# A change to a kernel

A Trainium2 kernel in raw Bass. Each change is traced through the code before it is run; then its result is given, and at the end why.

## The inputs

The reference program's inputs, by name, type and shape:

~~~text
x: float32 [50000, 128]
src: int32 [50000]
dst: int32 [50000]
edge_type_3: int32 [50000]
edge_type_8: int32 [50000]
L0_gnn_Wq: float32 [256, 128]
L0_gnn_bq: float32 [256]
L0_gnn_Wk: float32 [256, 128]
L0_gnn_bk: float32 [256]
L0_gnn_Wv: float32 [256, 128]
L0_gnn_bv: float32 [256]
L0_gnn_edge_emb: float32 [3, 256]
L0_gnn_Wo: float32 [128, 256]
L0_gnn_bo: float32 [128]
L1_gnn_weight: float32 [8, 128, 128]
L1_gnn_self_loop_weight: float32 [128, 128]
L1_gnn_bias: float32 [128]
~~~

## The kernel

This version passes the check below. Parts that the changes do not touch are left out, as marked.

~~~python
import concourse.bass as bass
from concourse import mybir
from contextlib import ExitStack
F32 = mybir.dt.float32
I32 = mybir.dt.int32
ALU = mybir.AluOpType
ACT = mybir.ActivationFunctionType
AX = mybir.AxisListType
P = 128
D = 128
H = 8
DH = 32
# ... lines 13 to 15 left out
T3 = 3
R = 8
J = 4
BF16 = mybir.dt.bfloat16
NT = 7
NB = -(-E // (P * J))
COLS = NB * J
ROWS = NB * P * J
EG = 4
G = P // EG
TOK = EG * H
NN = ROWS // (P * NT)
SPLIT = 3
EPS = 1e-5
SCALE = float(DH) ** -0.5
def is_past(b, k):
    return not isinstance(b, int) or b >= k
def exists(b, n=NB):
    return not isinstance(b, int) or 0 <= b < n
def counts(eng, *values):
    return [v if isinstance(v, int) else eng.to_reg(v) for v in values]
def build(nc, x, src, dst, et3, et8, wqT, bqR, wkT, bkR, wvT, bvR, embT, woT, bo, wrel, wself, bias1, out):
# ... lines 38 to 42 left out
    with ctx:
        def sb(name, shape, dt=F32):
            return ctx.enter_context(nc.sbuf_tensor(name, shape, dt))
        def sem(name):
            return ctx.enter_context(nc.semaphore(name))
        ident = sb("ident", [P, P])
# ... lines 49 to 55 left out
        part_no = sb("part_no", [P, 1], I32)
        part_f = sb("part_f", [P, 1])
        minus_half = sb("minus_half", [P, 2 * NT])
        zeros = sb("zeros", [P, D])
        wq = sb("wq", [P, HID])
# ... lines 61 to 79 stand in the diff
        b_self = sb("b_self", [P, D])
        raw = sb("raw", [P, 4, COLS], I32)
# ... lines 82 to 88 left out
        g_idx = sb("g_idx", [P, 2 * J], I32)
# ... lines 90 to 94 left out
        hg = sb("hg", [P, 2 * J, D])
        hTs = sb("hTs", [P, J * P])
        hTd = sb("hTd", [P, J * P])
# ... lines 98 to 104 left out
        ex = sb("ex", [P, G, H])
        den = sb("den", [P, G])
# ... lines 107 to 116 stand in the diff
        edge_p2 = sb("edge_p2", [P, 3 * J], BF16)
        same = sb("same", [P, J, P])
        same_b = sb("same_b", [P, J, P])
        earlier = sb("earlier", [P, J, P])
        count = sb("count", [P, J])
        moved = sb("moved", [P, J])
# ... lines 123 to 129 stand in the diff
        def pb(name, shape):
            return ctx.enter_context(nc.psum_tensor(name, shape, F32))
        psum = pb("psum", [P, 8 * 512])
        ps_a = psum[:, 0:1024]
        ps_b = psum[:, 1024:2048]
# ... lines 135 to 140 stand in the diff
            return psum[:, 2048 + 1024 * v:2048 + 1024 * v + NT * P].rearrange("p (k d) -> p k d", d=D)
        loaded = sem("loaded")
        pads_ready = sem("pads_ready")
        const_pool = sem("const_pool")
# ... lines 145 to 147 left out
        x1_set = sem("x1_set")
# ... lines 149 to 155 stand in the diff
        hTd_ready = sem("hTd_ready")
        q_psum = sem("q_psum")
        k_psum = sem("k_psum")
# ... lines 159 to 162 left out
        v_ready = sem("v_ready")
        s_psum = sem("s_psum")
        soft = sem("soft")
# ... lines 166 to 174 stand in the diff
        same_ready = sem("same_ready")
# ... lines 176 to 180 left out
        sidx_ready = sem("sidx_ready")
        o_psum = sem("o_psum")
        o_ready = sem("o_ready")
        sum_psum = sem("sum_psum")
        sum_ready = sem("sum_ready")
# ... lines 186 to 223 left out
        sum2 = sem("sum2")
# ... lines 225 to 239 left out
        r_same = [same, same_b]
# ... lines 241 to 255 stand in the diff
            def node_rows(t, n):
                return t[bass.ds(n * (P * NT), P * NT), :].rearrange("(p k) d -> p k d", k=NT)
            sp.wait_ge(pads_ready, 1)
            sp.dma_start(x1[N:N + P, :], zeros[:]).then_inc(x1_set, 16)
            sp.dma_start(x1[N + P:ROWS, :], zeros[0:ROWS - N - P, :]).then_inc(x1_set, 16)
# ... lines 261 to 292 left out
            with sp.Fori(4, NN - 7, 4) as n:
                for u in range(4):
# ... lines 295 to 312 stand in the diff
                    if is_past(n, 4):
                        sp.wait_ge(second.h, free)
                    sp.dma_start(n_x[u], node_rows(x1, n)).then_inc(second.loaded[u], 16)
# ... lines 316 to 356 left out
        def _(pool):
# ... lines 358 to 386 left out
            nc.gpsimd.memset(flat(a_blk), 0.0).then_inc(blocks_zero, 1)
            def gather(b, slots):
# ... lines 389 to 401 stand in the diff
                if is_past(b, 1) or j > 0:
                    pool.wait_ge(added, before)
                nc.gpsimd.indirect_dma_start(
# ... lines 405 to 436 stand in the diff
                nc.gpsimd.indirect_dma_start(
                    hg[:, J * u + j, :], None, h2,
                    bass.IndirectOffsetOnAxis(ap=g_idx[:, J * u + j:J * u + j + 1], axis=0)
                ).then_inc(gathered2[u], 16)
            def gather2_may_start(b, u):
                now, before = counts(pool, b + 1, b - 1)
                pool.wait_ge(const_pool, CONSTS)
                pool.wait_ge(g2idx, now)
                if is_past(b, 2):
                    pool.wait_ge(rT_psum, before)
            def scatter2(b, u, j):
                before, = counts(pool, 16 * (J * b + j))
                pool.wait_ge(const_pool, CONSTS)
                if is_past(b, 1) or j > 0:
                    pool.wait_ge(added2, before)
                nc.gpsimd.indirect_dma_start(
                    agg, bass.IndirectOffsetOnAxis(ap=r_idx[u][:, j:j + 1], axis=0),
                    r_sum[u][:, j, :], None, compute_op=ALU.add).then_inc(added2, 16)
            def body2(b, u):
# ... lines 456 to 484 stand in the diff
            def then(ins):
                prep_n[0] += 1
                ins.then_inc(prep, 1)
                dve.wait_ge(prep, prep_n[0])
# ... lines 489 to 534 left out
            for s in range(2):
# ... lines 536 to 543 left out
                nc.vector.tensor_copy(parts[:, :, 2 * J:3 * J], by_batch(raw[:, 2 + s, :]))
# ... lines 545 to 557 stand in the diff
                last = full
                for n in (1, 2):
                    then(nc.vector.tensor_tensor(rest, last, part, ALU.subtract))
                    then(nc.vector.tensor_copy(part, rest))
# ... lines 562 to 580 stand in the diff
                sv = ps_a[:].rearrange("p (n e) -> p n e", e=EG)
# ... lines 582 to 584 left out
                nc.vector.tensor_tensor(ov, sv, own, ALU.mult).then_inc(soft, 1)
            def softmax(b):
# ... lines 587 to 589 left out
                dve.wait_ge(soft, 8 * b + 1)
                nc.vector.tensor_reduce(sc[:].rearrange("p g h -> p (g h)"), ov, AX.X, ALU.add).then_inc(soft, 1)
                dve.wait_ge(soft, 8 * b + 2)
                nc.vector.tensor_reduce(mx[:], sc[:], AX.X, ALU.max).then_inc(soft, 1)
                dve.wait_ge(soft, 8 * b + 3)
# ... lines 595 to 600 stand in the diff
                nc.vector.reciprocal(rden[:], den[:]).then_inc(soft, 1)
                dve.wait_ge(soft, 8 * b + 6)
                nc.vector.tensor_tensor(pr[:], ex[:], rden[:].unsqueeze(2).to_broadcast([P, G, H]), ALU.mult
                                        ).then_inc(soft, 1)
                dve.wait_ge(soft, 8 * b + 7)
                nc.vector.tensor_tensor(av, pr[:].rearrange("p g h -> p (g h)").unsqueeze(2).to_broadcast([P, G * H, EG]),
                                        own, ALU.mult).then_inc(soft, 1)
            def turn_values(b):
                dve.wait_ge(v_ready, b + 1)
                if is_past(b, 1):
                    dve.wait_ge(m_psum, b)
# ... lines 612 to 621 stand in the diff
                    dve.wait_ge(key_kept, b)
                nc.vector.tensor_copy(edge_p[:], src_parts[:, bass.ds(b, 1), :].rearrange("p b j -> p (b j)")
                                      ).then_inc(parts_ready, 1)
                nc.vector.tensor_copy(edge_f[:], src_tab[:, bass.ds(b, 1), :].rearrange("p b j -> p (b j)")
                                      ).then_inc(edge_ready, 1)
            def repeats(b):
                dve.wait_ge(edge_ready, b + 1)
                dve.wait_ge(rows_psum, b + 1)
                if is_past(b, 1):
                    dve.wait_ge(sum_psum, b)
                nc.vector.tensor_tensor(same[:], ps_a[:, 0:512].rearrange("p (j e) -> p j e", j=J),
                                        edge_f[:, 0:J].unsqueeze(2).to_broadcast([P, J, P]), ALU.is_equal
# ... lines 634 to 640 stand in the diff
                                        ).then_inc(earlier_ready, 1)
                dve.wait_ge(earlier_ready, b + 1)
                nc.vector.tensor_reduce(count[:], earlier[:], AX.X, ALU.add).then_inc(count_ready, 1)
                dve.wait_ge(count_ready, b + 1)
                nc.vector.scalar_tensor_tensor(moved[:], count[:], 0.0, edge_f[:, J:2 * J], ALU.is_gt, ALU.mult
                                               ).then_inc(moved_ready, 1)
                dve.wait_ge(moved_ready, b + 1)
                nc.vector.tensor_tensor(s_keys[:, bass.ds(b, 1), :].rearrange("p b j -> p (b j)"), moved[:],
                                        edge_f[:, 0:J], ALU.add).then_inc(key_kept, 1)
            def scatter_rows(b):
                dve.wait_ge(key_kept, b + 1)
                if is_past(b, 1):
                    dve.wait_ge(added, 16 * J * b)
# ... lines 654 to 680 stand in the diff
                if is_past(n, 2):
                    dve.wait_ge(nself_out[v], n * 8 - 8 * v)
                nc.vector.tensor_tensor(n_out[v], n_self_ps(v), b_self[:].unsqueeze(1).to_broadcast([P, NT, D]),
                                        ALU.add).then_inc(nself, 1)
# ... lines 685 to 796 left out
        def _(act):
            act.wait_ge(pads_ready, 1)
            whole = E // COLS
            for i, t in enumerate((src, dst, et3, et8)):
                full = t[0:whole * COLS].rearrange("(p c) -> p c", c=COLS)
                act.dma_start(raw[0:112, i, :], full[0:112, :]).then_inc(loaded, 16)
                act.dma_start(raw[112:whole, i, :], full[112:whole, :]).then_inc(loaded, 16)
                act.dma_start(raw[whole:whole + 1, i, 0:E - whole * COLS],
                              t[whole * COLS:E].rearrange("(a c) -> a c", a=1)).then_inc(loaded, 16)
            act.dma_start(wq[:], wqT).then_inc(loaded, 16)
# ... lines 807 to 814 stand in the diff
            for n, b in enumerate((bqR, bkR, bvR)):
                act.dma_start(b_in[:, n, :], b).then_inc(loaded, 16)
# ... lines 817 to 830 left out
            def tile_sums(b):
# ... lines 832 to 864 stand in the diff
                    act.wait_ge(vT_ready, b)
                nc.scalar.copy(by_group(v_tok), by_head(ps_c[:])).then_inc(v_ready, 1)
            def edge_out(b):
# ... lines 868 to 897 stand in the diff
            def node_body(n, u):
# ... lines 899 to 914 left out
            def rel_turned(b, u):
# ... lines 916 to 918 left out
                nc.scalar.copy(r_T[u][:], ps_d[:]).then_inc(rT_ready, 1)
            def rel_sums(b, u):
# ... lines 921 to 927 stand in the diff
                if exists(b + 1):
# ... lines 929 to 938 left out
        def _(pe):
# ... lines 940 to 962 stand in the diff
                    for h in range(4 * half, 4 * half + 4):
                        for s in range(4):
# ... lines 965 to 976 stand in the diff
                    pe.wait_ge(v_ready, b)
                projection(ps_c, 0, wq, lambda j: hTs[:, P * j:P * (j + 1)], q_psum)
            def values(b):
                turned = hTd[:].rearrange("d (j n c e) -> d c n j e", j=J, c=4, e=EG)
# ... lines 981 to 992 stand in the diff
                    last = nc.tensor.matmul(ps_a[TOK * c:TOK * (c + 1), P * (g // 4):P * (g // 4 + 1)],
                                            q_tok[:, TOK * g:TOK * (g + 1)],
                                            k_blk[:, g].rearrange("p j t -> p (j t)"), start=True, stop=True)
                last.then_inc(s_psum, 1)
# ... lines 997 to 1003 stand in the diff
                    last = nc.tensor.matmul(ps_b[DH * j:DH * (j + 1), P * g8:P * (g8 + 1)],
                                            vT[:, TOK * n:TOK * (n + 1)],
                                            a_blk[:, n].rearrange("p c t -> p (c t)"), start=True, stop=True)
                last.then_inc(m_psum, 1)
            def key_rows(dest, parts, j):
                for k in range(2):
                    last = nc.tensor.matmul(dest, parts[:, J * k + j:J * k + j + 1].to_broadcast([P, P]), ident_b[:],
                                            start=(k == 0), stop=(k == 1))
# ... lines 1012 to 1019 stand in the diff
                    key_rows(ps_a[:, P * j:P * (j + 1)], edge_p, j)
                    last = nc.tensor.matmul(ps_a[:, 512 + P * j:512 + P * (j + 1)],
                                            edge_p[:, 2 * J + j:2 * J + j + 1].to_broadcast([P, P]), ident_b[:],
# ... lines 1023 to 1068 stand in the diff
            def node_body(n, u):
                v = u % 2
                if exists(n, NN):
# ... lines 1072 to 1074 left out
                    for k in range(NT):
                        last = nc.tensor.transpose(n_T_ps(v)[:, P * k:P * (k + 1)], n_h[v][:, k, :], ident[:])
                    last.then_inc(nT_psum, 1)
                if exists(n - 1, NN):
# ... lines 1079 to 1081 left out
                    for k in range(NT):
                        last = nc.tensor.matmul(n_self_ps(1 - v)[:, k, :], n_T[1 - v][:, P * k:P * (k + 1)], w_self[:],
# ... lines 1084 to 1091 left out
            def rel_turn(b, u):
# ... lines 1093 to 1095 left out
                for j in range(J):
                    last = nc.tensor.transpose(ps_d[:, P * j:P * (j + 1)], hg[:, J * u + j, :], ident[:])
# ... lines 1098 to 1145 left out
def kernel(**inputs):
# ... lines 1147 to 1150 left out
    def turned(name):
        return np.ascontiguousarray(np.asarray(inputs[name]).T)
# ... lines 1153 to 1158 stand in the diff
        "x": plain("x"), "src": plain("src"), "dst": plain("dst"),
        "et3": plain("edge_type_3"), "et8": plain("edge_type_8"),
# ... lines 1161 to 1167 stand in the diff
    aps = {k: nc.dram_tensor(f"in_{k}", a.shape, mb.dt.from_np(a.dtype), kind="ExternalInput").ap()
           for k, a in given.items()}
# ... lines 1170 to 1173 left out
~~~

## The check

Each version is built for the chip and then run in the instruction-level simulator with its race detector on. The run must end, and the outputs must be finite and agree with the reference within bounds. A version can fail by a data race, a semaphore race, a deadlock, NaN or inf, wrong values, a read of memory that it has not written, or a refusal by the build. The simulator fills memory that was never written with NaN and refuses most reads of bytes that still belong to an earlier tile.

## Change 1, to the kernel above

~~~diff
--- before.py
+++ after.py
@@ -61,19 +61,22 @@
         wk = sb("wk", [P, HID])
         wv = sb("wv", [P, HID])
         wo = sb("wo", [P, 2, D])
-        emb = sb("emb", [P, 2, SPLIT * T3])
+        wo_strips = sb("wo_strips", [P, H, D])
+        emb = sb("emb", [P, 2, P])
         BR = SPLIT * 4
         b_in = sb("b_in", [BR, 3, 2 * P])
         b_rows = sb("b_rows", [BR, 3, 2 * P], BF16)
         head_cols = sb("head_cols", [BR, 4, P], BF16)
         head_no = sb("head_no", [P, 4, P], I32)
         TR = SPLIT * T3
-        bo3 = sb("bo3", [TR, D])
-        type_f = sb("type_f", [TR, 1, D])
-        type_out = sb("type_out", [TR, 1, D], BF16)
-        split_part = sb("split_part", [BR, 3, 2 * P], BF16)
-        split_rest = sb("split_rest", [BR, 3, 2 * P])
-        split_mask = sb("split_mask", [BR, SPLIT + 1])
+        bo_rows = sb("bo_rows", [P, D])
+        type_f = sb("type_f", [P, 1, D])
+        type_out = sb("type_out", [P, 1, D], BF16)
+        split_part = sb("split_part", [P, 3, 2 * P], BF16)
+        split_rest = sb("split_rest", [P, 3, 2 * P])
+        split_mask = sb("split_mask", [P, SPLIT + 1])
+        row_of_strip = sb("row_of_strip", [P, 1])
+        row_bits = sb("row_bits", [P, 1], I32)
         type_of_row = sb("type_of_row", [P, 1])
         w_rel = sb("w_rel", [P, R, D])
         w_self = sb("w_self", [P, D])
@@ -107,10 +110,11 @@
         rden = sb("rden", [P, G])
         pr = sb("pr", [P, G, H])
         a_tok = sb("a_tok", [P, G * TOK])
+        a_turned = sb("a_turned", [P, G, TOK])
         a_blk = sb("a_blk", [P, G, 4, TOK])
         vT = sb("vT", [P, G * TOK])
         m_strip = sb("m_strip", [P, H, P])
-        m_dense = sb("m_dense", [P, 2, J, P])
+        summed_b = sb("summed_b", [P, J, D])
         edge_f = sb("edge_f", [P, 3 * J])
         edge_f2 = sb("edge_f2", [P, 3 * J])
         edge_p = sb("edge_p", [P, 3 * J], BF16)
@@ -123,7 +127,7 @@
         s_keys = sb("s_keys", [P, NB, J])
         s_idx = sb("s_idx", [P, J], I32)
         s_idx_b = sb("s_idx_b", [P, J], I32)
-        type_hot = sb("type_hot", [TR, J * P], BF16)
+        type_hot = sb("type_hot", [P, J * P], BF16)
         out_e = sb("out_e", [P, J, D])
         summed = sb("summed", [P, J, D])
         out_b = sb("out_b", [P, J, D])
@@ -135,6 +139,7 @@
         ps_c = psum[:, 2048:3072]
         ps_d = psum[:, 3072:3584]
         ps_e = psum[:, 3584:4096]
+        ps_o = psum[:, 2048:4096].rearrange("p (j w) -> p j w", j=J)[:, :, 0:P]
         def n_T_ps(v):
             return psum[:, 1024 * v:1024 * v + NT * P]
         def n_self_ps(v):
@@ -149,7 +154,8 @@
         prep = sem("prep")
         block = ctx.enter_context(nc.Block())
         gidx_ready = sem("gidx_ready")
-        gathered = sem("gathered")
+        gathered_s = sem("gathered_s")
+        gathered_d = sem("gathered_d")
         hT_psum_s = sem("hT_psum_s")
         hT_psum_d = sem("hT_psum_d")
         hTs_ready = sem("hTs_ready")
@@ -166,9 +172,9 @@
         ex_ready = sem("ex_ready")
         vT_ready = sem("vT_ready")
         aT_ready = sem("aT_ready")
+        a_blocked = sem("a_blocked")
         m_psum = sem("m_psum")
         m_ready = sem("m_ready")
-        m_moved = sem("m_moved")
         edge_ready = sem("edge_ready")
         parts_ready = sem("parts_ready")
         rows_psum = sem("rows_psum")
@@ -241,15 +247,15 @@
         r_sel = [out_e, out_b]
         r_idx = [s_idx, s_idx_b]
         r_key = [mx[:, 0:J], den[:, 0:J]]
-        r_sum = [summed[:], m_dense[:, 0]]
+        r_sum = [summed, summed_b]
         r_picked = [own_sc, a_tok, q_tok, v_tok]
         f_x = [piece(big[0], J * u, J) for u in range(2)]
         f_agg = [piece(big[0], J * (2 + u), J) for u in range(2)]
         f_out = [piece(big[1], J * u, J) for u in range(2)]
         TAIL = (N - (NN - 1) * P * NT) // NT
         TAIL_ROWS = N - (NN - 1) * P * NT - TAIL * NT
-        LOADS = 24
-        PREP_STEPS = 35
+        LOADS = 28
+        PREP_STEPS = 37
         CONSTS = 8
         @block.sync
         def _(sp):
@@ -295,18 +301,6 @@
                     first_body(n + u, u)
             for n in range(NN - 4, NN + 2):
                 first_body(n, n % 4)
-            def move_messages(b):
-                now, = counts(sp, b + 1)
-                if is_past(b, 1):
-                    sp.wait_ge(o_psum, b)
-                sp.wait_ge(m_ready, now)
-                for j in range(J):
-                    for q in range(4):
-                        sp.dma_start(m_dense[DH * q:DH * (q + 1), :, j, :],
-                                     m_strip[DH * j:DH * (j + 1), q::4, :]).then_inc(m_moved, 16)
-            move_messages(0)
-            with sp.Fori(1, NB) as b:
-                move_messages(b)
             def node_body(n, u):
                 free, normal, summed_up = counts(sp, NT * (n - 3), NT * (n - 1), n - 3)
                 if exists(n, NN):
@@ -389,13 +383,19 @@
                 for s in slots:
                     nc.gpsimd.indirect_dma_start(
                         hg[:, s, :], None, h1,
-                        bass.IndirectOffsetOnAxis(ap=g_idx[:, s:s + 1], axis=0)).then_inc(gathered, 16)
-            def gather_may_start(b):
+                        bass.IndirectOffsetOnAxis(ap=g_idx[:, s:s + 1], axis=0)
+                    ).then_inc(gathered_s if s < J else gathered_d, 16)
+            def targets_may_be_gathered(b):
                 now, before = counts(pool, b + 1, b)
                 pool.wait_ge(const_pool, CONSTS)
                 pool.wait_ge(gidx_ready, now)
                 if is_past(b, 1):
                     pool.wait_ge(hT_psum_d, before)
+            def sources_may_be_gathered(b):
+                before, = counts(pool, b)
+                pool.wait_ge(const_pool, CONSTS)
+                if is_past(b, 1):
+                    pool.wait_ge(hT_psum_s, before)
             def scatter(b, j):
                 before, = counts(pool, 16 * (J * b + j))
                 pool.wait_ge(const_pool, CONSTS)
@@ -405,32 +405,38 @@
                     x1, bass.IndirectOffsetOnAxis(ap=s_idx[:, j:j + 1], axis=0),
                     summed[:, j, :], None, compute_op=ALU.add).then_inc(added, 16)
             def body(i):
-                add, fetch = exists(i - 3), exists(i + 2)
+                add, fetch = exists(i - 2), exists(i + 2)
+                if fetch:
+                    targets_may_be_gathered(i + 2)
+                    gather(i + 2, (J, J + 1))
                 if add:
-                    pool.wait_ge(sum_ready, i - 2)
-                    pool.wait_ge(sidx_ready, i - 2)
-                    scatter(i - 3, 0)
-                    scatter(i - 3, 1)
+                    pool.wait_ge(sum_ready, i - 1)
+                    pool.wait_ge(sidx_ready, i - 1)
+                    scatter(i - 2, 0)
                 if fetch:
-                    gather_may_start(i + 2)
+                    gather(i + 2, (J + 2, J + 3))
+                if add:
+                    scatter(i - 2, 1)
+                if fetch:
+                    sources_may_be_gathered(i + 2)
                     gather(i + 2, (0, 1))
                 if add:
-                    scatter(i - 3, 2)
+                    scatter(i - 2, 2)
                 if fetch:
                     gather(i + 2, (2, 3))
                 if add:
-                    scatter(i - 3, 3)
-                if fetch:
-                    gather(i + 2, (4, 5, 6, 7))
+                    scatter(i - 2, 3)
             for b in range(2):
-                gather_may_start(b)
-                gather(b, range(2 * J))
-            for i in range(3):
+                targets_may_be_gathered(b)
+                gather(b, range(J, 2 * J))
+                sources_may_be_gathered(b)
+                gather(b, range(J))
+            pool.wait_ge(x1_set, 32)
+            for i in range(2):
                 body(i)
-            pool.wait_ge(x1_set, 32)
-            with pool.Fori(3, NB - 2) as i:
+            with pool.Fori(2, NB - 2) as i:
                 body(i)
-            for i in range(NB - 2, NB + 3):
+            for i in range(NB - 2, NB + 2):
                 body(i)
             node_scales(second)
             def gather2(b, u, j):
@@ -456,29 +462,29 @@
                 pool.wait_ge(sum2, b + 1)
                 pool.wait_ge(sidx2, b + 1)
                 scatter2(b, u, 0)
-                if exists(b + 2):
-                    gather2_may_start(b + 2, u)
-                    gather2(b + 2, u, 0)
+                if exists(b + 3):
+                    gather2_may_start(b + 3, 1 - u)
+                    gather2(b + 3, 1 - u, 0)
                 scatter2(b, u, 1)
-                if exists(b + 2):
-                    gather2(b + 2, u, 1)
-                    gather2(b + 2, u, 2)
+                if exists(b + 3):
+                    gather2(b + 3, 1 - u, 1)
+                    gather2(b + 3, 1 - u, 2)
                 scatter2(b, u, 2)
-                if exists(b + 2):
-                    gather2(b + 2, u, 3)
+                if exists(b + 3):
+                    gather2(b + 3, 1 - u, 3)
                 scatter2(b, u, 3)
             for u in range(2):
                 pool.wait_ge(second.h_out[u], 16 * (NN // 2))
                 pool.wait_ge(nself_out[u], 16 * (NN // 2))
-            for u in range(2):
-                gather2_may_start(u, u)
+            for b in range(3):
+                gather2_may_start(b, b % 2)
                 for j in range(J):
-                    gather2(u, u, j)
-            with pool.Fori(0, NB - 3, 2) as b:
+                    gather2(b, b % 2, j)
+            with pool.Fori(0, NB - 5, 2) as b:
                 for u in range(2):
                     body2(b + u, u)
-            for u in range(2):
-                body2(NB - 2 + u, u)
+            for b in range(NB - 4, NB):
+                body2(b, b % 2)
         @block.vector
         def _(dve):
             prep_n = [0]
@@ -545,13 +551,12 @@
                 then(nc.vector.tensor_scalar(key_bits[:], raw[:, s, :], 255, None, ALU.bitwise_and))
                 nc.vector.tensor_tensor(parts[:, :, 0:J], key, by_batch(key_bits[:]), ALU.subtract)
                 then(nc.vector.tensor_copy(parts[:, :, J:2 * J], by_batch(key_bits[:])))
-            def masks(rows):
-                n = rows // SPLIT
-                then(nc.vector.tensor_scalar(split_mask[0:rows, 3:4], part_f[0:rows], float(n), None, ALU.is_ge))
-                then(nc.vector.tensor_scalar(split_mask[0:rows, 2:3], part_f[0:rows], float(2 * n), None, ALU.is_ge))
+            def masks(rows, row_no, n):
+                then(nc.vector.tensor_scalar(split_mask[0:rows, 3:4], row_no, float(n), None, ALU.is_ge))
+                then(nc.vector.tensor_scalar(split_mask[0:rows, 2:3], row_no, float(2 * n), None, ALU.is_ge))
                 then(nc.vector.tensor_tensor(split_mask[0:rows, 1:2], split_mask[0:rows, 3:4], split_mask[0:rows, 2:3],
                                              ALU.subtract))
-                then(nc.vector.tensor_scalar(split_mask[0:rows, 0:1], part_f[0:rows], float(n), None, ALU.is_lt))
+                then(nc.vector.tensor_scalar(split_mask[0:rows, 0:1], row_no, float(n), None, ALU.is_lt))
             def split(full, parts, rows, part, rest):
                 then(nc.vector.tensor_copy(part, full))
                 then(nc.vector.tensor_scalar(parts, part, split_mask[0:rows, 0:1], None, ALU.mult))
@@ -562,19 +567,22 @@
                     then(nc.vector.scalar_tensor_tensor(parts, part, split_mask[0:rows, n:n + 1], parts,
                                                         ALU.mult, ALU.add))
                     last = rest
-            masks(BR)
-            split(b_in[:], b_rows[:], BR, split_part[:], split_rest[:])
-            masks(TR)
-            then(nc.vector.tensor_tensor(type_of_row[0:TR], split_mask[0:TR, 3:4], split_mask[0:TR, 2:3], ALU.add))
-            then(nc.vector.scalar_tensor_tensor(type_of_row[0:TR], type_of_row[0:TR], -float(T3), part_f[0:TR],
+            masks(BR, part_f[0:BR], 4)
+            split(b_in[:], b_rows[:], BR, split_part[0:BR], split_rest[0:BR])
+            then(nc.vector.tensor_scalar(row_bits[:], part_no[:], DH - 1, None, ALU.bitwise_and))
+            then(nc.vector.tensor_copy(row_of_strip[:], row_bits[:]))
+            masks(P, row_of_strip[:], T3)
+            then(nc.vector.tensor_tensor(type_of_row[:], split_mask[:, 3:4], split_mask[:, 2:3], ALU.add))
+            then(nc.vector.scalar_tensor_tensor(type_of_row[:], type_of_row[:], -float(T3), row_of_strip[:],
                                                 ALU.mult, ALU.add))
             dve.wait_ge(type_psum, 1)
-            then(nc.vector.tensor_tensor(type_f[:, 0, :], ps_d[0:TR, 0:D], bo3[:], ALU.add))
-            split(type_f[:], type_out[:], TR, split_part[0:TR, 0:1, 0:D], split_rest[0:TR, 0:1, 0:D])
+            then(nc.vector.tensor_tensor(type_f[:, 0, :], ps_d[:, 0:D], bo_rows[:], ALU.add))
+            split(type_f[:], type_out[:], P, split_part[:, 0:1, 0:D], split_rest[:, 0:1, 0:D])
             assert prep_n[0] == PREP_STEPS
             def gather_rows(b):
                 if is_past(b, 1):
-                    dve.wait_ge(gathered, 16 * 2 * J * b)
+                    dve.wait_ge(gathered_s, 16 * J * b)
+                    dve.wait_ge(gathered_d, 16 * J * b)
                 nc.vector.tensor_copy(g_idx[:], gather_idx[:, bass.ds(b, 1), :].rearrange("p b j -> p (b j)")
                                       ).then_inc(gidx_ready, 1)
             def scores_first(b):
@@ -595,6 +603,8 @@
                 nc.vector.tensor_tensor(cen[:], sc[:], mx[:].unsqueeze(2).to_broadcast([P, G, H]), ALU.subtract
                                         ).then_inc(soft, 1)
                 turn_values(b)
+                if exists(b - 2):
+                    scatter_rows(b - 2)
                 dve.wait_ge(ex_ready, b + 1)
                 nc.vector.tensor_reduce(den[:], ex[:], AX.X, ALU.add).then_inc(soft, 1)
                 dve.wait_ge(soft, 8 * b + 5)
@@ -612,10 +622,9 @@
                 nc.vector.transpose(vT[:], v_tok[:]).then_inc(vT_ready, 1)
             def turn_attention(b):
                 dve.wait_ge(soft, 8 * (b + 1))
-                for c in range(4):
-                    s = slice(TOK * c, TOK * (c + 1))
-                    nc.vector.transpose(a_blk[s, :, c, :], a_tok[s, :].rearrange("p (n t) -> p n t", t=TOK)
-                                        ).then_inc(aT_ready, 1)
+                if is_past(b, 1):
+                    dve.wait_ge(a_blocked, 4 * b)
+                nc.vector.transpose(a_turned[:].rearrange("p n t -> p (n t)"), a_tok[:]).then_inc(aT_ready, 1)
             def stage_edges(b):
                 if is_past(b, 1):
                     dve.wait_ge(rows_psum, b)
@@ -634,7 +643,7 @@
                                         ).then_inc(same_ready, 1)
                 if is_past(b, 1):
                     dve.wait_ge(o_psum, b)
-                nc.vector.tensor_scalar(type_hot[:], ps_a[0:TR, 512:1024], type_of_row[0:TR], None, ALU.is_equal
+                nc.vector.tensor_scalar(type_hot[:], ps_a[:, 512:1024], type_of_row[:], None, ALU.is_equal
                                         ).then_inc(hot_ready, 1)
                 dve.wait_ge(same_ready, b + 1)
                 nc.vector.tensor_tensor(earlier[:], same[:], lower[:].unsqueeze(1).to_broadcast([P, J, P]), ALU.mult
@@ -654,27 +663,27 @@
                 nc.vector.tensor_copy(s_idx[:], s_keys[:, bass.ds(b, 1), :].rearrange("p b j -> p (b j)")
                                       ).then_inc(sidx_ready, 1)
             def body(i):
-                if exists(i - 3):
-                    scatter_rows(i - 3)
-                if exists(i - 2):
-                    stage_edges(i - 2)
+                if exists(i - 1):
+                    stage_edges(i - 1)
                 if exists(i):
                     scores_first(i)
                 if exists(i + 2):
                     gather_rows(i + 2)
                 if exists(i):
                     softmax(i)
-                if exists(i - 2):
-                    repeats(i - 2)
+                elif exists(i - 2):
+                    scatter_rows(i - 2)
                 if exists(i):
                     turn_attention(i)
+                if exists(i - 1):
+                    repeats(i - 1)
             gather_rows(0)
             gather_rows(1)
-            for i in range(3):
+            for i in range(2):
                 body(i)
-            with dve.Fori(3, NB - 2) as i:
+            with dve.Fori(2, NB - 2) as i:
                 body(i)
-            for i in range(NB - 2, NB + 3):
+            for i in range(NB - 2, NB + 2):
                 body(i)
             def node_self(n, v):
                 dve.wait_ge(nself_psum, n + 1)
@@ -807,8 +816,10 @@
             act.dma_start(wk[:], wkT).then_inc(loaded, 16)
             act.dma_start(wv[:], wvT).then_inc(loaded, 16)
             act.dma_start(wo[:], woT.rearrange("(a p) o -> p a o", p=P)).then_inc(loaded, 16)
+            for j in range(J):
+                act.dma_start(wo_strips[DH * j:DH * (j + 1)], woT.rearrange("(h d) o -> d h o", d=DH)).then_inc(loaded, 16)
             act.dma_start(emb[:], embT.rearrange("(a p) t -> p a t", p=P)).then_inc(loaded, 16)
-            act.dma_start(bo3[:], bo.rearrange("(a d) -> a d", a=1).to_broadcast([TR, D])).then_inc(loaded, 16)
+            act.dma_start(bo_rows[:], bo.rearrange("(a d) -> a d", a=1).to_broadcast([P, D])).then_inc(loaded, 16)
             act.dma_start(w_rel[:], wrel.rearrange("r d o -> d r o")).then_inc(loaded, 16)
             act.dma_start(w_self[:], wself).then_inc(loaded, 16)
             act.dma_start(b_self[:], bias1.rearrange("(a d) -> a d", a=1).to_broadcast([P, D])).then_inc(loaded, 16)
@@ -832,33 +843,44 @@
                 act.wait_ge(sum_psum, b + 1)
                 if is_past(b, 1):
                     act.wait_ge(added, 16 * J * b)
-                nc.scalar.copy(summed[:].rearrange("p j d -> p (j d)"), ps_e[:]).then_inc(sum_ready, 1)
+                nc.scalar.copy(summed[:].rearrange("p j d -> p (j d)"), ps_d[:]).then_inc(sum_ready, 1)
             def exponent(b):
                 act.wait_ge(soft, 8 * b + 4)
                 nc.scalar.activation(ex[:], cen[:], ACT.Exp, scale=SCALE).then_inc(ex_ready, 1)
             def messages(b):
                 act.wait_ge(m_psum, b + 1)
                 if is_past(b, 1):
-                    act.wait_ge(m_moved, 256 * b)
+                    act.wait_ge(o_psum, b)
                 nc.scalar.copy(m_strip[:].rearrange("p h (g e) -> p h g e", e=EG),
                                ps_b[:].rearrange("p (g h e) -> p h g e", h=H, e=EG)).then_inc(m_ready, 1)
-            def turned(b):
+            def turned_targets(b):
+                act.wait_ge(hT_psum_d, b + 1)
+                nc.scalar.copy(hTd[:], ps_e[:]).then_inc(hTd_ready, 1)
+            def turned_sources(b):
                 act.wait_ge(hT_psum_s, b + 1)
                 nc.scalar.copy(hTs[:], ps_d[:]).then_inc(hTs_ready, 1)
-                act.wait_ge(hT_psum_d, b + 1)
-                nc.scalar.copy(hTd[:], ps_e[:]).then_inc(hTd_ready, 1)
+            def attention_blocks(b):
+                act.wait_ge(aT_ready, b + 1)
+                if is_past(b, 1):
+                    act.wait_ge(m_psum, b)
+                for c in range(4):
+                    s = slice(TOK * c, TOK * (c + 1))
+                    nc.scalar.copy(a_blk[s, :, c, :], a_turned[s]).then_inc(a_blocked, 1)
             def by_group(t):
                 return t[:].rearrange("p (n h e) -> p n h e", h=H, e=EG)
             def by_head(t):
                 return t.rearrange("p (h n e) -> p n h e", h=H, e=EG)
             def keys_and_queries(b):
                 act.wait_ge(k_psum, b + 1)
-                for j in range(J):
+                def keys(j):
                     s = slice(DH * j, DH * (j + 1))
                     nc.scalar.copy(k_blk[s, :, j, :].rearrange("p n (h e) -> p n h e", h=H), by_head(ps_b[s, :])
                                    ).then_inc(k_ready, 1)
+                for j in range(J - 1):
+                    keys(j)
                 act.wait_ge(q_psum, b + 1)
                 nc.scalar.copy(by_group(q_tok), by_head(ps_c[:])).then_inc(q_ready, 1)
+                keys(J - 1)
             def values(b):
                 act.wait_ge(v_psum, b + 1)
                 if is_past(b, 1):
@@ -868,30 +890,33 @@
                 act.wait_ge(o_psum, b + 1)
                 if is_past(b, 1):
                     act.wait_ge(sum_psum, b)
-                nc.scalar.copy(out_e[:].rearrange("p j d -> p (j d)"), ps_d[:]).then_inc(o_ready, 1)
+                nc.scalar.copy(out_e[:], ps_o).then_inc(o_ready, 1)
             def body(i):
-                if exists(i + 1):
-                    turned(i + 1)
+                if exists(i - 1):
+                    attention_blocks(i - 1)
+                if exists(i - 2):
+                    edge_out(i - 2)
                 if exists(i):
                     exponent(i)
                 if exists(i - 1):
                     messages(i - 1)
                 if exists(i + 1):
-                    keys_and_queries(i + 1)
-                if exists(i - 2):
-                    edge_out(i - 2)
-                if exists(i + 1):
-                    values(i + 1)
+                    turned_targets(i + 1)
                 if exists(i - 2):
                     tile_sums(i - 2)
+                if exists(i + 1):
+                    turned_sources(i + 1)
+                    keys_and_queries(i + 1)
+                    values(i + 1)
             act.wait_ge(blocks_zero, 2)
             act.wait_ge(loaded, 16 * LOADS)
-            turned(0)
+            turned_targets(0)
+            turned_sources(0)
             keys_and_queries(0)
             values(0)
-            for i in range(3):
+            for i in range(2):
                 body(i)
-            with act.Fori(3, NB - 1) as i:
+            with act.Fori(2, NB - 1) as i:
                 body(i)
             for i in range(NB - 1, NB + 2):
                 body(i)
@@ -921,7 +946,7 @@
                 act.wait_ge(sum2_psum, b + 1)
                 if is_past(b, 2):
                     act.wait_ge(added2, 16 * J * (b - 1))
-                nc.scalar.copy(r_sum[u].rearrange("p j d -> p (j d)"), ps_c[:, 0:512]).then_inc(sum2, 1)
+                nc.scalar.copy(r_sum[u][:].rearrange("p j d -> p (j d)"), ps_c[:, 0:512]).then_inc(sum2, 1)
             def rel_body(b, u):
                 if exists(b - 1):
                     rel_sums(b - 1, 1 - u)
@@ -940,23 +965,29 @@
             pe.wait_ge(loaded, 16 * LOADS)
             pe.wait_ge(const_ready, 1)
             for a in range(2):
-                last = nc.tensor.matmul(ps_d[0:TR, 0:D], emb[:, a, :], wo[:, a, :], start=(a == 0), stop=(a == 1))
+                last = nc.tensor.matmul(ps_d[:, 0:D], emb[:, a, :], wo[:, a, :], start=(a == 0), stop=(a == 1))
             last.then_inc(type_psum, 1)
             pe.wait_ge(prep, PREP_STEPS)
-            def turn(b):
-                pe.wait_ge(gathered, 16 * 2 * J * (b + 1))
-                if is_past(b, 4):
-                    pe.wait_ge(o_ready, b - 3)
+            def turn_targets(b):
+                pe.wait_ge(gathered_d, 16 * J * (b + 1))
+                if is_past(b, 3):
+                    pe.wait_ge(o_ready, b - 2)
+                elif is_past(b, 1):
+                    pe.wait_ge(hTd_ready, b)
+                for j in range(J):
+                    last = nc.tensor.transpose(ps_e[:, P * j:P * (j + 1)], hg[:, J + j, :], ident[:])
+                last.then_inc(hT_psum_d, 1)
+            def turn_sources(b):
+                pe.wait_ge(gathered_s, 16 * J * (b + 1))
+                if is_past(b, 3):
+                    pe.wait_ge(sum_ready, b - 2)
+                elif is_past(b, 1):
+                    pe.wait_ge(hTs_ready, b)
                 for j in range(J):
                     last = nc.tensor.transpose(ps_d[:, P * j:P * (j + 1)], hg[:, j, :], ident[:])
                 last.then_inc(hT_psum_s, 1)
-                if is_past(b, 4):
-                    pe.wait_ge(sum_ready, b - 3)
-                for j in range(J):
-                    last = nc.tensor.transpose(ps_e[:, P * j:P * (j + 1)], hg[:, J + j, :], ident[:])
-                last.then_inc(hT_psum_d, 1)
-            def projection(dest, n, w, cols, done):
-                for half in range(2):
+            def projection(dest, n, w, cols, done=None, halves=(0, 1)):
+                for half in halves:
                     bank = slice(512 * half, 512 * (half + 1))
                     nc.tensor.matmul(dest[:, bank], b_rows[:, n, P * half:P * (half + 1)],
                                      head_cols[:].rearrange("p h c -> p (h c)"), start=True, stop=False)
@@ -965,12 +996,15 @@
                             last = nc.tensor.matmul(dest[DH * s:DH * (s + 1), P * h:P * (h + 1)],
                                                     w[:, DH * h:DH * (h + 1)], cols(s),
                                                     start=False, stop=(h % 4 == 3))
-                last.then_inc(done, 1)
+                if done is not None:
+                    last.then_inc(done, 1)
             def keys(b):
                 pe.wait_ge(hTd_ready, b + 1)
                 if is_past(b, 2):
                     pe.wait_ge(m_ready, b - 1)
-                projection(ps_b, 1, wk, lambda j: hTd[:, P * j:P * (j + 1)], k_psum)
+                projection(ps_b, 1, wk, lambda j: hTd[:, P * j:P * (j + 1)], halves=(0,))
+                turn_sources(b)
+                projection(ps_b, 1, wk, lambda j: hTd[:, P * j:P * (j + 1)], k_psum, halves=(1,))
             def queries(b):
                 pe.wait_ge(hTs_ready, b + 1)
                 if is_past(b, 1):
@@ -981,12 +1015,12 @@
                 pe.wait_ge(q_ready, b + 1)
                 projection(ps_c, 2, wv, lambda c: turned[:, c], v_psum)
             def scores(b):
-                now, before = counts(pe, b + 1, b - 2)
+                now, before = counts(pe, b + 1, b - 1)
                 all_k, = counts(pe, J * (b + 1))
                 pe.wait_ge(const_ready, 1)
                 pe.wait_ge(k_ready, all_k)
                 pe.wait_ge(q_ready, now)
-                if is_past(b, 3):
+                if is_past(b, 2):
                     pe.wait_ge(hot_ready, before)
                 for g in range(G):
                     c = g % 4
@@ -997,7 +1031,7 @@
             def messages(b):
                 turned_all, now = counts(pe, 4 * (b + 1), b + 1)
                 pe.wait_ge(const_ready, 1)
-                pe.wait_ge(aT_ready, turned_all)
+                pe.wait_ge(a_blocked, turned_all)
                 pe.wait_ge(vT_ready, now)
                 for n in range(G):
                     g8, j = n // J, n % J
@@ -1012,8 +1046,8 @@
                 return last
             def rows(b):
                 pe.wait_ge(parts_ready, b + 1)
-                if exists(b + 2):
-                    pe.wait_ge(soft, 8 * (b + 2) + 1)
+                if exists(b + 1):
+                    pe.wait_ge(soft, 8 * (b + 1) + 1)
                 elif is_past(b, 1):
                     pe.wait_ge(hot_ready, b)
                 for j in range(J):
@@ -1023,46 +1057,55 @@
                                             start=True, stop=True)
                 last.then_inc(rows_psum, 1)
             def edge_out(b):
-                pe.wait_ge(m_moved, 256 * (b + 1))
+                pe.wait_ge(m_ready, b + 1)
                 pe.wait_ge(hot_ready, b + 1)
+                if exists(b + 2):
+                    pe.wait_ge(v_ready, b + 3)
+                    pe.wait_ge(hTs_ready, b + 3)
+                else:
+                    pe.wait_ge(sum_ready, b)
+                for h in range(H):
+                    for j in range(J):
+                        strip = slice(DH * j, DH * (j + 1))
+                        nc.tensor.matmul(ps_o[:, j], m_strip[strip, h, :], wo_strips[strip, h, :],
+                                         start=(h == 0), stop=False, tile_position=(DH * j, 0))
                 for j in range(J):
-                    o = ps_d[:, P * j:P * (j + 1)]
-                    nc.tensor.matmul(o, m_dense[:, 0, j, :], wo[:, 0, :], start=True, stop=False)
-                    nc.tensor.matmul(o, m_dense[:, 1, j, :], wo[:, 1, :], start=False, stop=False)
-                    last = nc.tensor.matmul(o, type_hot[:, P * j:P * (j + 1)], type_out[:], start=False, stop=True)
+                    strip = slice(DH * j, DH * j + TR)
+                    last = nc.tensor.matmul(ps_o[:, j], type_hot[strip, P * j:P * (j + 1)], type_out[strip, 0],
+                                            start=False, stop=True, tile_position=(DH * j, 0))
                 last.then_inc(o_psum, 1)
             def tile_sums(b):
                 pe.wait_ge(o_ready, b + 1)
                 pe.wait_ge(same_ready, b + 1)
                 for j in range(J):
-                    last = nc.tensor.matmul(ps_e[:, P * j:P * (j + 1)], same[:, j, :], out_e[:, j, :],
+                    last = nc.tensor.matmul(ps_d[:, P * j:P * (j + 1)], same[:, j, :], out_e[:, j, :],
                                             start=True, stop=True)
                 last.then_inc(sum_psum, 1)
             def body(i):
                 if exists(i):
                     scores(i)
-                if exists(i + 1):
-                    turn(i + 1)
+                if exists(i - 2):
+                    edge_out(i - 2)
                 if exists(i - 1):
                     messages(i - 1)
+                if exists(i + 1):
+                    turn_targets(i + 1)
                 if exists(i - 2):
-                    rows(i - 2)
+                    tile_sums(i - 2)
                 if exists(i + 1):
                     keys(i + 1)
                     queries(i + 1)
-                if exists(i - 2):
-                    edge_out(i - 2)
+                if exists(i - 1):
+                    rows(i - 1)
                 if exists(i + 1):
                     values(i + 1)
-                if exists(i - 2):
-                    tile_sums(i - 2)
-            turn(0)
+            turn_targets(0)
             keys(0)
             queries(0)
             values(0)
-            for i in range(3):
+            for i in range(2):
                 body(i)
-            with pe.Fori(3, NB - 1) as i:
+            with pe.Fori(2, NB - 1) as i:
                 body(i)
             for i in range(NB - 1, NB + 2):
                 body(i)
@@ -1153,6 +1196,9 @@
     def by_head(name):
         b = np.asarray(inputs[name]).reshape(2, 4, DH)
         return np.ascontiguousarray(np.tile(np.tile(b, (1, 1, 4)).transpose(1, 0, 2).reshape(4, 2 * P), (SPLIT, 1)))
+    def rows_of_types(name):
+        e = np.tile(turned(name), (1, -(-DH // T3)))[:, 0:DH]
+        return np.ascontiguousarray(np.tile(e, (1, J)))
     def plain(name):
         return np.ascontiguousarray(inputs[name])
     given = {
@@ -1161,7 +1207,7 @@
         "wqT": turned("L0_gnn_Wq"), "bqR": by_head("L0_gnn_bq"),
         "wkT": turned("L0_gnn_Wk"), "bkR": by_head("L0_gnn_bk"),
         "wvT": turned("L0_gnn_Wv"), "bvR": by_head("L0_gnn_bv"),
-        "embT": np.ascontiguousarray(np.tile(turned("L0_gnn_edge_emb"), (1, SPLIT))), "woT": turned("L0_gnn_Wo"), "bo": plain("L0_gnn_bo"),
+        "embT": rows_of_types("L0_gnn_edge_emb"), "woT": turned("L0_gnn_Wo"), "bo": plain("L0_gnn_bo"),
         "wrel": plain("L1_gnn_weight"), "wself": plain("L1_gnn_self_loop_weight"), "bias1": plain("L1_gnn_bias"),
     }
     nc = bacc.Bacc("TRN2", target_bir_lowering=False, num_devices=1)
~~~

### Trace

1. Hunks in order.
- Buffers: `wo_strips`, `a_turned`, `summed_b`, `row_of_strip` and `row_bits` are new. `m_dense` goes. `emb`, `type_*`, `split_*` and `type_hot` widen to 128 partitions.
- PSUM: `ps_o` is the first 128 columns of banks 4 to 7.
- Semaphores: `gathered` is split into `_s` and `_d`, `a_blocked` is new, `m_moved` goes. `r_sum` changes, LOADS 24→28, PREP_STEPS 35→37.
- SP: `move_messages` is removed.
- Pool: gathers are split, scatter lags 2 instead of 3, and `gather2` runs 3 ahead.
- DVE: masks per strip, one transpose into `a_turned`, stage and repeats lag 1.
- ACT: reordered, with new `attention_blocks`. `tile_sums` reads `ps_d`; `edge_out` reads `ps_o`.
- PE: `turn` is split, `turn_sources` sits inside `keys`, and `edge_out` uses four row strips.
- Host: `embT` is rebuilt.

2. Counts. The new loop adds 4 `wo_strips` loads: 24+4=28. Two `then` calls are added: 35+2=37. Both close.

3. Data layout. The old move put `m_strip[32j+d, q+4a]` at `m_dense[32q+d, a, j]`, against `wo` row 128a+32q+d, which is 32h+d for h=q+4a. The new `wo_strips[32j+d, h, o]` is `woT[32h+d, o]`. The sum over h is the same.
Types: row r of a strip carries type r%3. `masks(P, row_of_strip[:], T3)` gives thirds at 0–2, 3–5 and 6 up, and `type_of_row` is r−3·(mask3+mask2). `slice(DH * j, DH * j + TR)` reads only r=0..8, where these agree. `emb` has 33 columns cut to 32, times 4, which is 128. Values close.

4. Do the four row strips collide in PSUM? The Trainium skill's PSUM page says different row tiles may not access one bank at the same time. `ps_o[:, j]` starts at column 2048+512j, so strip j has bank 4+j to itself. The start flag at h=0 clears only that bank. The type matmul stays in strip j. Strips start at 0/32/64/96 for both operands, matching `tile_position=(DH * j, 0)`. Legal, and no collision.

5. Are banks 4–7 free when `edge_out(i-2)` runs in PE body(i)? Take i=5, b=3.
- It waits `v_ready` 6, so values(5) has been copied from banks 4,5.
- It waits `hTs_ready` 6, so bank 6 has been copied.
- Bank 7 was copied before keys(5), which waited `hTd_ready` 6.
- Old sums in bank 6: turn_sources(5) waited `sum_ready` 3, which is tile_sums(2).
- Tail b=NB-2: it waits `sum_ready` NB-2. values(NB-1) was covered in body(NB-1), where b+2=NB-1 exists.
Closed.

6. After it, turn_targets(6) waits `o_ready` 4, so ACT has read all of `ps_o`. That guards bank 7, and in PE order banks 4,5 for queries(6). tile_sums(3) waits `o_ready` 4 before bank 6. turn_sources(6) waits `sum_ready` 4. First trips: b=1 and b=2 use `hTd_ready` and `hTs_ready`; b=3 (i=2) uses `o_ready` 1, which is edge_out(0) in the same body. Closed.

7. `ps_a`: scores(5) waits `hot_ready` 4, which is repeats(3) in DVE body(4). rows(4) waits `soft` 41, which is the read of scores(5). scores(1) has no wait on hot. Is the DVE read of scores(0) ordered? ACT body(0) runs exponent(0), waiting `soft` 4, before keys_and_queries(1), and scores(1) waits `k_ready` 8. Closed by that ACT order. rows(NB-1) waits `hot_ready` NB-1.

8. `ps_b`: messages(4) overwrites keys(5) after scores(5) waited `k_ready` 24, which includes the deferred `keys(J - 1)`. keys(6) waits `m_ready` 5. Splitting the halves leaves each bank's accumulation group whole, since turn_sources writes bank 6 only.

9. Attention. The transpose into `a_turned` waits `a_blocked` 4b. ACT waits `aT_ready` b+1 and `m_psum` b before writing `a_blk`, and PE waits `a_blocked` 4(b+1). The off-diagonal zeros come before, by ACT's `blocks_zero` wait. The 32×32 block transpose followed by a strip copy gives the old bytes. `m_strip` is overwritten only after `o_psum` b.

10. Gathers. `g_idx` is rewritten only after both counts reach 64b. Source gathers have no index wait, but they follow the target wait on the same queue. `hg` halves are guarded by `hT_psum_d` and `hT_psum_s`. For block 1: both reach 1 from turn_targets(0) and from keys(0), which needs `hTd_ready` 1, ACT's first copy. No counter can be filled early by the next block.

11. Is there a cycle in body(i)?
- PE edge_out(i-2) needs repeats(i-2) and messages(i-2), both in body(i-1).
- PE messages(i-1) needs ACT attention_blocks(i-1), first in ACT body(i), which needs only DVE body(i-1).
- ACT edge_out(i-2) needs PE edge_out, which stands before messages.
- exponent(i) needs DVE max and cen. DVE reaches them after gather_rows(i+2), which needs pool body(i-1).
- Pool body(i-1) needs `sum_ready` i-2 and `sidx_ready` i-2, plus turn_sources(i). All are body(i-1) work.
- turn_values(i) waits `m_psum` i, met as above. scatter_rows(i-2) waits for the scatters of block i-3, in pool body(i-1).
- repeats(i-1) waits `sum_psum` i-1 and `o_psum` i-1, both before rows(i-1) or with it in PE body(i), and rows needs only stage_edges and the first soft.
No cycle.

12. Loop ends. The loops start at 2; b=0 inside them gives waits for 0, which pass. DVE ends with scatter_rows(NB-1) at NB+1. Pool scatters NB-1 at NB+1. PE and ACT finish edge_out(NB-1) at NB+1. `same` and `type_hot` are rewritten only after `sum_psum` and `o_psum`.

13. SP. Removing the move lets SP go on sooner to loading `x1`. The move never waited on the scatters, so another wait must guard that load; the lines before the node calls are left out.

14. Second layer. gather2(b+3, 1-u) uses slot (b+3)%2=1-u and waits `rT_psum` b+2, so turn(b+1) has freed that slot. `Fori(0, NB - 5, 2)` with even NB covers 0..NB-5; the tail covers NB-4..NB-1, and fetches end at NB-1. The first gather2(2,0) waits `g2idx` 3 and `rT_psum` 1 before any scatter2. The DVE lines that raise `g2idx` are left out. Index and sum buffers are two deep (`r_idx`, `r_sum`), and ACT's sum waits only `added2` 64(b-1). A residual risk stays.

15. Space. Growth is 4096+4096+2048+952+8−4096, about 7 KiB per partition. The total cannot be formed because declarations are left out. Semaphores grow by one.

16. Weighing: no printed line yields a fault. The riskiest new access is `ps_o` over banks 4–7, closed by `pe.wait_ge(hTs_ready, b + 3)`, `v_ready` b+3 and `o_ready` b-2. The remaining doubts are the hidden DVE loop behind the deeper `gather2`, and space. The forecast is a pass.

Verdict before the run: it passes the check (chance of passing: 77 in 100).

### Result

The version passed the check.

## Why change 1 passed

A near version failed with a data race:

~~~text
PsumBankConflict: PSUM bank conflict (core 0): PE WRITE(psum) and the earlier PE WRITE(psum) both use PSUM bank 5, partitions 0-31, and nothing orders them: the earlier instruction is PE instruction #502 and engine PE is only synchronized with PE instructions through #440. PSUM collision: two Tensor Engine matmuls from different row tiles (stationary operands at SBUF partitions 32 and 0, tiling mode 32x128) write the same PSUM bank quadrant (partitions 0-127 and 0-127) without ordering. The PE array runs different row tiles of one tiling mode concurrently; on trn2 this is NRT error 1004 (PSUM_COLLISION) at 4 or more fp32 columns per matmul and silently wrong sums at 1-2 columns.
[cut]
~~~

From that version to this one (the hunks that bear on the fault; 7 others are left out):

~~~diff
--- before.py
+++ after.py
@@ -70,10 +70,12 @@
         head_no = sb("head_no", [P, 4, P], I32)
         TR = SPLIT * T3
-        bo3 = sb("bo3", [TR, D])
-        type_f = sb("type_f", [TR, 1, D])
-        type_out = sb("type_out", [TR, 1, D], BF16)
-        split_part = sb("split_part", [BR, 3, 2 * P], BF16)
-        split_rest = sb("split_rest", [BR, 3, 2 * P])
-        split_mask = sb("split_mask", [BR, SPLIT + 1])
+        bo_rows = sb("bo_rows", [P, D])
+        type_f = sb("type_f", [P, 1, D])
+        type_out = sb("type_out", [P, 1, D], BF16)
+        split_part = sb("split_part", [P, 3, 2 * P], BF16)
+        split_rest = sb("split_rest", [P, 3, 2 * P])
+        split_mask = sb("split_mask", [P, SPLIT + 1])
+        row_of_strip = sb("row_of_strip", [P, 1])
+        row_bits = sb("row_bits", [P, 1], I32)
         type_of_row = sb("type_of_row", [P, 1])
         w_rel = sb("w_rel", [P, R, D])
@@ -126,5 +128,5 @@
         s_idx = sb("s_idx", [P, J], I32)
         s_idx_b = sb("s_idx_b", [P, J], I32)
-        type_hot = sb("type_hot", [TR, J * P], BF16)
+        type_hot = sb("type_hot", [P, J * P], BF16)
         out_e = sb("out_e", [P, J, D])
         summed = sb("summed", [P, J, D])
@@ -567,13 +568,15 @@
                                                         ALU.mult, ALU.add))
                     last = rest
-            masks(BR)
-            split(b_in[:], b_rows[:], BR, split_part[:], split_rest[:])
-            masks(TR)
-            then(nc.vector.tensor_tensor(type_of_row[0:TR], split_mask[0:TR, 3:4], split_mask[0:TR, 2:3], ALU.add))
-            then(nc.vector.scalar_tensor_tensor(type_of_row[0:TR], type_of_row[0:TR], -float(T3), part_f[0:TR],
+            masks(BR, part_f[0:BR], 4)
+            split(b_in[:], b_rows[:], BR, split_part[0:BR], split_rest[0:BR])
+            then(nc.vector.tensor_scalar(row_bits[:], part_no[:], DH - 1, None, ALU.bitwise_and))
+            then(nc.vector.tensor_copy(row_of_strip[:], row_bits[:]))
+            masks(P, row_of_strip[:], T3)
+            then(nc.vector.tensor_tensor(type_of_row[:], split_mask[:, 3:4], split_mask[:, 2:3], ALU.add))
+            then(nc.vector.scalar_tensor_tensor(type_of_row[:], type_of_row[:], -float(T3), row_of_strip[:],
                                                 ALU.mult, ALU.add))
             dve.wait_ge(type_psum, 1)
-            then(nc.vector.tensor_tensor(type_f[:, 0, :], ps_d[0:TR, 0:D], bo3[:], ALU.add))
-            split(type_f[:], type_out[:], TR, split_part[0:TR, 0:1, 0:D], split_rest[0:TR, 0:1, 0:D])
+            then(nc.vector.tensor_tensor(type_f[:, 0, :], ps_d[:, 0:D], bo_rows[:], ALU.add))
+            split(type_f[:], type_out[:], P, split_part[:, 0:1, 0:D], split_rest[:, 0:1, 0:D])
             assert prep_n[0] == PREP_STEPS
             def gather_rows(b):
@@ -641,5 +644,5 @@
                 if is_past(b, 1):
                     dve.wait_ge(o_psum, b)
-                nc.vector.tensor_scalar(type_hot[:], ps_a[0:TR, 512:1024], type_of_row[0:TR], None, ALU.is_equal
+                nc.vector.tensor_scalar(type_hot[:], ps_a[:, 512:1024], type_of_row[:], None, ALU.is_equal
                                         ).then_inc(hot_ready, 1)
                 dve.wait_ge(same_ready, b + 1)
@@ -1060,4 +1063,6 @@
                     pe.wait_ge(v_ready, b + 3)
                     pe.wait_ge(hTs_ready, b + 3)
+                else:
+                    pe.wait_ge(sum_ready, b)
                 for h in range(H):
                     for j in range(J):
@@ -1066,6 +1071,7 @@
                                          start=(h == 0), stop=False, tile_position=(DH * j, 0))
                 for j in range(J):
-                    last = nc.tensor.matmul(ps_o[:, j], type_hot[:, P * j:P * (j + 1)], type_out[:],
-                                            start=False, stop=True)
+                    strip = slice(DH * j, DH * j + TR)
+                    last = nc.tensor.matmul(ps_o[:, j], type_hot[strip, P * j:P * (j + 1)], type_out[strip, 0],
+                                            start=False, stop=True, tile_position=(DH * j, 0))
                 last.then_inc(o_psum, 1)
             def tile_sums(b):
~~~

The delicate place is the last product that `edge_out` adds into each `ps_o[:, j]`. The strip products for `j` use row tile `DH * j`. The near version added the type term with `type_hot[:, P * j:P * (j + 1)]` and `type_out[:]`, which held only rows 0 to 8 and so used row tile 0. For `j = 1` that sets partition 32 against partition 0 in bank 5, as its message says.

The rule stands in the message and on the Trainium skill's PSUM page: different row tiles must not write one bank at the same time. Program order on the PE does not help.

Here `strip = slice(DH * j, DH * j + TR)` and `tile_position=(DH * j, 0)` keep every product of `edge_out` for bank 4+j in row tile j. The type rows exist in all four strips because `type_hot` and `type_out` are now built on 128 partitions. The kernel before the change contracted all 128 partitions of `m_dense` rather than separate 32-row strips.

The near version also lacked `pe.wait_ge(sum_ready, b)` in the `else` branch. Without it the last two `edge_out` calls would likely overwrite bank 6 while ACT still copies `tile_sums(b-1)` (not run).

On a chip. No chip run of this version is shown, and a pass in the simulator leaves that open.

The trace in hindsight. The forecast was right. Step 4 met the near version's fault: within `edge_out`, bank 4+j has one row tile, type product included.

False words:
- Step 1: `emb` does "widen to 128 partitions". It had 128; its last dimension grew from 9 to 128.
- Step 11: `attention_blocks(i-1)` "needs only DVE body(i-1)". It also waits `m_psum` i-1, from PE body(i-1). No cycle follows.
- Step 11: "rows needs only stage_edges and the first soft". rows(NB-1) waits `hot_ready` NB-1 instead of `soft`.
- Step 14: ACT's sum "waits only `added2`". It also waits `sum2_psum` b+1.

Step 5's tail named only NB-2; NB-1 also closes, on `sum_ready` NB-1.

Steps 13, 14 and 15 rested on left-out lines, and step 14 on an assumed even NB. The pass settles them for the simulator and build.

To carry over. When a contraction is split into 32-row strips with one PSUM bank each, check that every later product added to that bank, small side terms included, starts in the same row tile or is ordered behind the earlier ones by a wait or an explicit drain, since PE order does not separate row tiles of one tiling mode.
